# A change to a kernel

A Trainium2 kernel in raw Bass. Each change is traced through the code before it is run; then its result is given, and at the end why.

## The inputs

From the reference program:

~~~python
kernel_name = 'mk_adaln_attn_ffn_d1_seqx_r8_0cfcb1'
~~~

The reference program's inputs, by name, type and shape:

~~~text
x: float32 [8, 128, 128]
cond_1024: float32 [8, 128]
L0_cond_Wx: float32 [128, 128]
L0_cond_Wh: float32 [128, 128]
L0_cond_b: float32 [128]
L0_attn_latent_w: float32 [128, 36]
L0_attn_latent_b: float32 [36]
L0_attn_Wd_w: float32 [16, 128, 36]
L0_attn_Wd_b: float32 [16, 36]
L0_attn_out_w: float32 [576, 128]
L0_attn_out_b: float32 [128]
L0_cond2_conv_b: float32 [128]
L0_cond2_Wp: float32 [128, 128]
L0_cond2_bp: float32 [128]
L0_cond2_Ws: float32 [128, 64]
L0_cond2_bs: float32 [64]
L0_cond2_A_log: float32 [64]
L0_cond2_dt_log: float32 [64]
L0_cond2_Wo: float32 [64, 128]
L0_cond2_bo: float32 [128]
L0_ffn_Wqkv: float32 [6, 128, 3072]
L0_ffn_q_scale: float32 [6, 64]
L0_ffn_k_scale: float32 [6, 64]
L0_ffn_Wo: float32 [6, 1024, 128]
L0_ffn_ln_g: float32 [6, 128]
L0_ffn_ln_b: float32 [6, 128]
L0_ffn_W1: float32 [6, 128, 682]
L0_ffn_b1: float32 [6, 682]
L0_ffn_W2: float32 [6, 341, 128]
L0_ffn_b2: float32 [6, 128]
~~~

## The kernel

This version passes the check below. Parts that the changes do not touch are left out, as marked.

~~~python
from contextlib import ExitStack
import concourse.bass as bass
import numpy as np
from concourse import mybir
ALU = mybir.AluOpType
ACT = mybir.ActivationFunctionType
AX_X = mybir.AxisListType.X
F32 = mybir.dt.float32
BF16 = mybir.dt.bfloat16
F32R = mybir.dt.float32r
I32 = mybir.dt.int32
P = 128
NB = 8
T = 128
D = 128
MASKED = -1e30
AH, AL = 16, 36
# ... lines 18 to 20 left out
INNER = FH * FD
FI = 341
FI_CUTS = [(0, 128), (128, 256), (256, FI)]
HALF = FD // 2
UNITS = DEPTH * NB
PV_CUTS = [(0, 6), (6, 11), (11, 16)]
BANK = 512
TANH_CLAMP = 7.99881172180175781
SMALL_SQ = float(np.float32(0.0004) * np.float32(0.0004))
TANH_N = (-2.76076847742355e-16, 2.00018790482477e-13, -8.60467152213735e-11, 5.12229709037114e-08,
          1.48572235717979e-05, 6.37261928875436e-04, 4.89352455891786e-03)
TANH_Q = (1.19825839466702e-06, 1.18534705686654e-04, 2.26843463243900e-03, 4.89352518554385e-03)
BLOCKS = (TANH_N[0:4], TANH_N[3:7], TANH_Q)
CLEAR = ((0, 0, 0), (0, 2, 5), (0, 3, 8))
UPPER = -4096
REST_BANKS_H, REST_BANK_X = (2, 3), 6
SUM_BANK_X = 4
OWN_BANKS = (5, 7)
# ... lines 39 to 44 stand in the diff
    t = np.arange(T, dtype=np.float32)
    freqs = t[:, None] * inv_freq[None, :]
    base = ((half + 0.4 * FD) / (1.4 * FD)).astype(np.float32)
    power = (t - T // 2) / np.float32(WIN // 2)
    scale = (base[None, :] ** power[:, None]).astype(np.float32)
    cos, sin = np.cos(freqs), np.sin(freqs)
    rot = [np.concatenate(a, 1) for a in (
        (cos * scale, cos * scale), (sin * scale, -sin * scale),
        (cos / scale, cos / scale), (sin / scale, -sin / scale))]
    i, j = np.arange(T)[:, None], np.arange(T)[None, :]
    causal = np.where(i >= j, 0.0, MASKED)
    window = np.where((i < j) | (i > j + WIN), MASKED, 0.0)
    shift = (j == i + 1).astype(np.float32)
    return {
        "rope": np.stack(rot, 1).astype(np.float32),
        "eye": np.eye(P, dtype=np.float32),
        "upto": (i <= j).astype(np.float32),
        "shift": shift,
# ... lines 63 to 70 left out
def program(nc, A, out):
    ctx = ExitStack()
    with ctx:
        def sb(name, shape, dt=F32):
            return ctx.enter_context(nc.sbuf_tensor(name, shape, dt))
        def sem(name):
            return ctx.enter_context(nc.semaphore(name))
        bank = ctx.enter_context(nc.psum_tensor("bank", [P, 8, BANK], F32))
        eye = sb("eye", [P, P])
# ... lines 80 to 118 left out
        X1 = sb("X1", [P, NB, D])
        X = sb("X", [P, NB, D])
        with nc.sbuf_tensor("diag_h", [P, 2, NB, D], F32R) as diag_h, nc.sbuf_tensor(
                "diag_x", [P, 2, NB, D], F32R) as diag_x:
            diag_tiles = [diag_h, diag_x]
# ... lines 124 to 194 left out
        fix_keep = own(1, NB, 3, 10)
        fix_add = in_sq[:, 84 * NB:114 * NB].rearrange("p (n a k) -> p n a k", a=3, k=10)
        fix_trace = sb("fix_trace", [P, NB, 3, 10])
        q_keep = own(1, NB, Q_TERMS)
        q_seq = sb("q_seq", [P, NB, Q_TERMS])
        q_trace = own(0, NB, Q_TERMS)
        h_own = q_trace[:, :, Q_TERMS - 1]
        h_now = sb("h_now", [P, NB])
        den_upper = sb("den_upper", [P, NB])
        den_part = own(1, NB, 2)
        quot_part = sb("quot_part", [P, NB, 2])
        clamped, rc, q0, nq, small_x = (own(0, NB) for _ in range(5))
        q_tmp = sb("q_tmp", [P, 4, NB])
        diag = [tile[:] for tile in diag_tiles]
        tri = [tile[:] for tile in (qT, kT)]
        guess_x = b1[:].rearrange("p a n -> p (a n)")[:, 0:NB * (D + 1)].rearrange("p (n k) -> p n k", k=D + 1)
        x_part = [tile[:].rearrange("p b c -> p (b c)").rearrange("p (t n) -> p t n", n=NB) for tile in (X, X1)]
        w_tmp = qk[:, 0:2, 0:D]
# ... lines 213 to 218 stand in the diff
        in_gate = sem("in_gate")
        in_const = sem("in_const")
        in_w = sem("in_w")
        stored = sem("stored")
        pool_up = sem("pool_up")
        ones_ready = sem("ones_ready")
        xT_pe = sem("xT_pe")
        xT_sb = sem("xT_sb")
        cond_pe = sem("cond_pe")
        cond_ready = sem("cond_ready")
        bp_pe = sem("bp_pe")
        bpc_ready = sem("bpc_ready")
        rnn_const = sem("rnn_const")
        w_split = sem("w_split")
        rnn_op = sem("rnn_op")
        h_ready = sem("h_ready")
        split_h = sem("split_h")
        x_split = sem("x_split")
        guess_placed = sem("guess_placed_h")
# ... lines 238 to 244 stand in the diff
        x_scanned = sem("x_scanned")
        sum_ready = [sem("sum_h"), sem("sum_x")]
        h_made = sem("h_made")
        h_static = sem("h_static")
        own_const = sem("own_const")
        guessed = sem("guessed_x")
        diff_ready = sem("diff_h")
        rest_ready = [sem("rest_h"), sem("rest_x")]
        rest_placed = [sem("rest_placed_h"), sem("rest_placed_x")]
        sum_placed = [sem("sum_placed_h"), sem("sum_placed_x")]
        a_q = sem("a_q")
        a_qT = sem("a_qT")
        a_kv = sem("a_kv")
        a_kvT = sem("a_kvT")
        a_kn = sem("a_kn")
        a_kna = sem("a_kna")
        a_s = sem("a_s")
        a_mx = sem("a_mx")
# ... lines 263 to 272 left out
        a_x1 = sem("a_x1")
        a_kept = sem("a_kept")
# ... lines 275 to 330 left out
        def slots(eng, units, stages, slot):
            def run(i):
                slot(i, i % 2, *(0 <= i - n < units for n in range(stages)), i < units - 1)
            for i in range(4):
                run(i)
            with eng.Fori(2, units // 2 - 1) as pair:
                slot(2 * pair, 0, *[True] * stages, True)
                slot(2 * pair + 1, 1, *[True] * stages, True)
            for i in range(units - 2, units + stages - 1):
                run(i)
        def value(eng, x):
            return x if isinstance(x, int) else eng.snap(x)
        def place(eng, unit):
            return value(eng, unit % NB), value(eng, unit // NB), value(eng, (unit // NB) % 2)
        def one(tile, n):
            return tile[:, n] if isinstance(n, int) else tile[:, bass.ds(n, 1)].rearrange(
# ... lines 347 to 352 left out
        def _(sp):
            sp.dma_start(x_tok[:], A["x"].rearrange("b t c -> t b c")).then_inc(in_x, 16)
            sp.dma_start(eye[:], A["eye"]).then_inc(in_x, 16)
            sp.dma_start(cond[:], A["cond_1024"]).then_inc(in_x, 16)
            sp.dma_start(upto[:], A["upto"]).then_inc(in_x, 16)
            sp.dma_start(wx[:], A["L0_cond_Wx"]).then_inc(in_rnn, 16)
            sp.dma_start(wh[:], A["L0_cond_Wh"]).then_inc(in_rnn, 16)
            sp.dma_start(rnn_b[:], column("L0_cond_b")).then_inc(in_rnn, 16)
            sp.dma_start(masks32[:], A["masks"]).then_inc(in_const, 16)
            sp.dma_start(shift[:], A["shift"]).then_inc(in_const, 16)
            sp.dma_start(rope[:], A["rope"]).then_inc(in_const, 16)
            for n, name in enumerate(("L0_ffn_q_scale", "L0_ffn_k_scale")):
                sp.dma_start(qk_scale[:, n].rearrange("p l d -> p (l d)"),
                             over_rows(A[name].rearrange("l d -> (l d)"), DEPTH * FD)).then_inc(in_const, 16)
            sp.dma_start(wp[:], A["L0_cond2_Wp"]).then_inc(in_const, 16)
            sp.dma_start(conv_b[:], column("L0_cond2_conv_b")).then_inc(in_const, 16)
            sp.dma_start(bp[:], column("L0_cond2_bp")).then_inc(in_const, 16)
            sp.wait_ge(pool_up, 1)
            for at in (0, ODD):
                sp.dma_start(latw[:, at:at + AL], A["L0_attn_latent_w"]).then_inc(in_att, 16)
                sp.dma_start(latb[at:at + AL, :], column("L0_attn_latent_b")).then_inc(in_att, 16)
                sp.dma_start(wd[:, :, at:at + AL],
                             A["L0_attn_Wd_w"].rearrange("(j o) c l -> o c j l", o=2)[at // ODD]).then_inc(in_att, 16)
                sp.dma_start(wdb[at:at + AL, :], A["L0_attn_Wd_b"].rearrange("(j o) l -> o l j", o=2)[at // ODD],
                             allow_slow_non_contiguous=True).then_inc(in_att, 16)
            sp.dma_start(outw[:, 0:4, :], A["L0_attn_out_w"][0:512, :].rearrange("(k p) c -> p k c", p=P)).then_inc(
                in_att, 16)
            sp.dma_start(outw[0:64, 4, :], A["L0_attn_out_w"][512:576, :]).then_inc(in_att, 16)
            sp.dma_start(outb[:], over_rows(A["L0_attn_out_b"], D)).then_inc(in_att, 16)
            sp.dma_start(ws[:], A["L0_cond2_Ws"]).then_inc(in_gate, 16)
            sp.dma_start(bs[:], column("L0_cond2_bs")).then_inc(in_gate, 16)
            sp.dma_start(wo2[:], A["L0_cond2_Wo"]).then_inc(in_gate, 16)
            sp.dma_start(bo2[:], over_rows(A["L0_cond2_bo"], D)).then_inc(in_gate, 16)
            sp.dma_start(gate_z[:, NB * T:NB * T + 1], column("L0_cond2_A_log")).then_inc(in_gate, 16)
            sp.dma_start(gate_z[:, NB * T + 1:NB * T + 2], column("L0_cond2_dt_log")).then_inc(in_gate, 16)
            for src, dst in (("L0_ffn_ln_g", ln_g), ("L0_ffn_ln_b", ln_b)):
                sp.dma_start(dst[:], A[src].rearrange("l c -> c l"), allow_slow_non_contiguous=True).then_inc(in_gate, 16)
            def load_layer(layer, half):
                def row(name):
                    return A[name][bass.ds(layer, 1)]
                for dst, src in (
                    (qkv_w[:, half], row("L0_ffn_Wqkv").rearrange("a c n -> c (a n)")),
                    (o_w[:, half], row("L0_ffn_Wo").rearrange("a (k p) c -> p (a k) c", p=P)),
                    (w1[:, half], row("L0_ffn_W1").rearrange("a c n -> c (a n)")),
                    (b1[:, half], row("L0_ffn_b1").to_broadcast([P, 2 * FI])),
                    (w2[:, half, 0:2], row("L0_ffn_W2")[:, 0:256].rearrange("a (k p) c -> p (a k) c", p=P)),
                    (w2[0:FI - 256, half, 2], row("L0_ffn_W2")[:, 256:FI].rearrange("a p c -> p (a c)")),
# ... lines 400 to 405 stand in the diff
            load_layer(0, 0)
            sp.wait_ge(in_w, LAYER_LOADS)
            load_layer(1, 1)
            for layer in range(2, DEPTH):
                sp.wait_ge(in_w, LAYER_LOADS * layer)
                sp.wait_ge(x_ready, NB * layer)
                load_layer(layer, layer % 2)
            sp.wait_ge(fin_ready, 1)
            sp.dma_start(out.rearrange("b t c -> t b c"), o_fin[:]).then_inc(stored, 16)
            sp.wait_ge(stored, 16)
        @block.gpsimd
        def _(pool):
            for tile in (f_add[:], rest_seq, fix_add):
                pool.memset(tile, 0.0)
            pool.memset(xT[:, T:T + 2, :], 0.0)
            pool.memset(offset[:, 0:1], -OFFSET)
            pool.memset(offset[:, 1:2], OFFSET)
# ... lines 423 to 445 left out
            pool.tensor_copy(eye16[:], eye[:])
# ... lines 447 to 454 left out
            for layer in range(DEPTH):
                for n in range(2):
                    pool.tensor_tensor(rope_l[:, layer, 2 * n:2 * n + 2, :], rope[:, 2 * n:2 * n + 2, :],
                                       qk_scale[:, n, layer, :].unsqueeze(1).to_broadcast([P, 2, FD]), ALU.mult)
            pool.wait_ge(cond_ready, 1)
            for k in range(NB):
                pool.tensor_scalar(conv_w[:, k, :], wp[:], condT[:, k:k + 1], None, ALU.mult)
            def triangle(n, src, half, done):
                rows = slice(4 * half, 4 * half + 4)
                pool.tensor_tensor(tri[n][:, rows, :], upto[:].unsqueeze(1).to_broadcast([P, 4, D]),
                                   src[:, rows].unsqueeze(2).to_broadcast([P, 4, D]), ALU.mult).then_inc(done, 1)
            def place_sums_x(half, count):
                rows = slice(4 * half, 4 * half + 4)
                src = guess_x[:, rows, 1:]
                pool.wait_ge(guessed, count)
                pool.tensor_tensor(adds[1][:, rows, :, 1], src,
                                   offset[:, 0:1].unsqueeze(2).to_broadcast([P, 4, D]), ALU.add)
                pool.tensor_scalar(adds[1][:, rows, :, 2], src, -1.0, OFFSET, ALU.mult, ALU.add).then_inc(
                    sum_placed[1], 1)
            def diagonal(n, d, half, values, done):
# ... lines 475 to 483 stand in the diff
            pool.tensor_scalar(minus_eye, eye[:], -1.0, None, ALU.mult).then_inc(rnn_const, 1)
# ... lines 485 to 503 stand in the diff
                for half in range(2):
                    diagonal(0, 0, half, part[:, 0, 4 * half:4 * half + 4], diag_upper_h)
                pool.tensor_copy(hT[:, bass.ds(t, 1), :].rearrange("p a n -> p (a n)"), h_now[:]).then_inc(h_ready, 1)
                diagonal(0, 1, 1, part[:, 1, 4:8], diag_lower_h[1])
# ... lines 508 to 520 stand in the diff
            pool.tensor_copy(hT[:, T, :], h_now[:]).then_inc(h_ready, 1)
            pool.wait_ge(in_att, IN_ATT)
            pool.wait_ge(xT_pe, 2)
            pool.tensor_tensor(x_tok[:], x_tok[:], outb[:].unsqueeze(1).to_broadcast([P, NB, D]),
                               ALU.add).then_inc(pool_up, 1)
            def keep(i, par, new, mid, old, ahead):
                if mid:
                    pool.wait_ge(a_x1, value(pool, i))
                    pool.tensor_copy(one(X1, value(pool, i - 1)), x1s[:, 1 - par, :]).then_inc(a_kept, 1)
            slots(pool, NB, 3, keep)
            def slot(i, par, new, score, mid, old, ahead):
                def link(ins, semaphore, count):
                    ins.then_inc(semaphore, 1)
                    pool.wait_ge(semaphore, count)
                i = value(pool, i)
                def chunk(c):
                    pool.wait_ge(rot_ready, four + (c + 1))
                    if score:
# ... lines 539 to 549 left out
                    pool.tensor_tensor(heads_of(qk[:, c, :], 8), heads_of(qk[:, c, :], 8),
                                       rs[:, c, :].unsqueeze(2).to_broadcast([P, 8, FD]),
# ... lines 552 to 555 left out
                    link(pool.tensor_tensor(rstd[:, 0:1], mv[:, 1:2], eps[:], ALU.add), ln_link, i - 1)
                    pool.tensor_tensor(rstd[:, 1:2], rstd[:, 0:1], halfs[:, 0:1], ALU.pow).then_inc(rstd_ready, 1)
                    pool.tensor_tensor(xmb[:, par, :], xm[:, par, :], one(b2, half), ALU.add).then_inc(xmb_ready, 1)
                if new:
                    twelve = value(pool, 12 * i)
                    four = value(pool, 4 * i)
                    for c in range(4):
                        chunk(c)
                if mid:
                    norm()
            slots(pool, UNITS, 4, slot)
        @block.scalar
        def _(act):
            act.wait_ge(xT_pe, 2)
            act.copy(xT[:, 0:T, 4:8].rearrange("c t b -> c b t"), heads_of(bank[:, 1, :], 4, T)).then_inc(xT_sb, 1)
            act.wait_ge(bp_pe, 1)
            act.activation(bpc[:], bank[:, 3, 0:1], ACT.Identity, bias=bp[:], scale=1.0).then_inc(bpc_ready, 1)
            def lower_h():
# ... lines 574 to 584 stand in the diff
                               bank[:, SUM_BANK_X, :].rearrange("p (n k) -> p n k", k=D), ACT.Identity,
                               bias=offset[:, 1:2], scale=1.0).then_inc(guessed, 1)
            def place_guess_h(half, count):
                act.wait_ge(sum_ready[0], count)
                act.activation(adds[0][:, 4 * half:4 * half + 4, :, 1], bank[:, half, :].rearrange("p (n k) -> p n k", k=D),
                               ACT.Identity, bias=offset[:, 0:1], scale=1.0).then_inc(guess_placed, 1)
            def place_minus_h(count):
                act.wait_ge(diff_ready, count)
                act.activation(adds[0][:, 0:4, :, 2], bank[:, 0, :].rearrange("p (n k) -> p n k", k=D),
                               ACT.Identity, bias=offset[:, 1:2], scale=-1.0).then_inc(minus_placed[0], 1)
            def place_rests_x(half, count):
                act.wait_ge(rest_ready[1], count)
                act.copy(adds[1][:, 4 * half:4 * half + 4, :, 0],
                         bank[:, REST_BANK_X, :].rearrange("p (n i) -> p n i", i=D)).then_inc(rest_placed[1], 1)
            def place_rests_h(half, count):
                act.wait_ge(rest_ready[0], count)
                for m in range(2):
                    rows = slice(4 * half + 2 * m, 4 * half + 2 * m + 2)
                    act.copy(adds[0][:, rows, :, 0],
                             bank[:, REST_BANKS_H[half], 2 * m * D:2 * m * D + 2 * D].rearrange(
                                 "p (n i) -> p n i", i=D)).then_inc(rest_placed[0], 1)
            act.wait_ge(in_x, 64)
# ... lines 607 to 621 stand in the diff
                lower_h()
                place_minus_h(counts[0])
                place_rests_h(0, counts[0])
                act.wait_ge(sum_placed[1], counts[1])
# ... lines 626 to 635 stand in the diff
                four = value(act, 4 * i)
                two = value(act, 2 * i)
                def exp(n, sub):
                    act.wait_ge(a_sub, sub)
                    act.activation(prob[:, 1024 * n:1024 * n + 1024], prob[:, 1024 * n:1024 * n + 1024], ACT.Exp,
                                   scale=float(D // AH) ** -0.5).then_inc(a_exp, 1)
                def probs(c):
                    act.wait_ge(a_pT, four + (c - 3))
                    act.copy(probT[:, 4 * c:4 * c + 4, :], heads_of(bank[:, 4 + c % 2, :], 4, T)).then_inc(a_pTe, 1)
                if new:
                    act.wait_ge(a_kv, i + 1)
                    act.activation(kvT[:, par, :], bank[0:ODD + AL, 7, 0:T], ACT.Identity, bias=latb[:],
                                   scale=1.0).then_inc(a_kvT, 1)
                if mid:
                    exp(1, two)
                if new:
                    act.wait_ge(a_kn, i + 1)
                    act.copy(kv_aug[:, par, 0:AL], bank[:, 7, T:T + AL]).then_inc(a_kna, 1)
# ... lines 654 to 664 left out
                if old:
                    b = value(act, i - 2)
                    act.wait_ge(g_proj, b + 1)
                    act.activation(one(gate_zb, b), bank[0:SN, 0, 0:T], ACT.Identity, bias=bpc[0:SN, :], scale=1.0)
                    act.activation(one(gate_u, b), bank[0:SN, 0, T:2 * T], ACT.Identity, bias=bs[:], scale=1.0)
                    act.activation(one(gate_c, b), bank[SN:2 * SN, 0, 0:T], ACT.Tanh, bias=bpc[SN:2 * SN, :],
                                   scale=1.0).then_inc(g_pre, 1)
# ... lines 672 to 683 left out
            act.activation(gate_e[:], gate_e[:], ACT.Exp, scale=-1.0).then_inc(g_a, 1)
# ... lines 685 to 693 left out
            def slot(i, par, new, score, mid, old, ahead):
# ... lines 695 to 707 left out
                def exp(n, sub):
                    act.wait_ge(s_sub, sub)
                    act.activation(prob[:, 1024 * n:1024 * n + 1024], prob[:, 1024 * n:1024 * n + 1024], ACT.Exp,
                                   scale=8.0).then_inc(s_exp, 1)
# ... lines 712 to 714 left out
                def turned(c):
                    act.wait_ge(qkT_ready, four + (c - 3))
                    dst = (qT, kT)[c % 2]
                    h = 4 * (c // 2)
                    act.copy(dst[:, h:h + 4, :], heads_of(bank[:, 4 + c % 2, :], 4, T)).then_inc(qkT_copied, 1)
# ... lines 720 to 726 left out
                if old:
                    layer = place(act, i - 3)[1]
                    act.wait_ge(xnT_ready, i - 2)
                    act.activation(xnT[:], bank[:, 6, 0:T], ACT.Identity, scale=ln_g[:, bass.ds(layer, 1)],
                                   bias=ln_b[:, bass.ds(layer, 1)]).then_inc(xnT_copied, 1)
# ... lines 732 to 764 left out
                if ahead:
                    shifted(i + 1, 1 - par)
                if new:
                    values(1)
                act.wait_ge(warm_ready, two + 2)
                act.activation(warm[:, 1:2], warm[:, 0:1], ACT.Exp).then_inc(warm_ready, 1)
            bring(0, 0)
            shifted(0, 0)
            act.copy(warm[:], eye[:, 0:2]).then_inc(warm_ready, 1)
            act.wait_ge(warm_ready, 1)
            slots(act, UNITS, 4, slot)
        @block.vector
        def _(dve):
            dve.memset(ones_row[:], 1.0).then_inc(ones_ready, 1)
            dve.wait_ge(xT_pe, 1)
            dve.tensor_copy(xT[:, 0:T, 0:4].rearrange("c t b -> c b t"), heads_of(bank[:, 0, :], 4, T)).then_inc(xT_sb, 1)
            dve.wait_ge(cond_pe, 1)
# ... lines 782 to 787 stand in the diff
            dve.wait_ge(own_const, 1)
            dve.memset(f_keep[:, :, 1, 0:1], 1.0)
            dve.memset(fix_keep[:, :, 1, 0:1], 1.0)
            for link in (2, 3):
                dve.memset(fix_keep[:, :, :, link:10:3], 1.0)
            dve.memset(q_keep[:, :, 1:Q_TERMS - 1], 1.0).then_inc(own_const, 1)
            dve.wait_ge(own_const, 2)
            count = [0]
            def step(ins):
                count[0] += 1
                ins.then_inc(rnn_op, 1)
                return count[0]
            def after(n):
                dve.wait_ge(rnn_op, n)
            def upper(dst, src):
                return step(dve.tensor_scalar(dst.bitcast(I32), src.bitcast(I32), UPPER, None, ALU.bitwise_and))
            def tt(dst, a, b, op):
                return step(dve.tensor_tensor(dst, a, b, op))
            def open_step(this):
                dve.wait_ge(h_made, this)
                dve.tensor_copy(h_now[:], h_own).then_inc(h_static, 1)
                for m in range(2):
                    rows = slice(2 * m, 2 * m + 2)
                    dve.tensor_tensor(tri[0][:, rows, :], upto[:].unsqueeze(1).to_broadcast([P, 2, D]),
                                      h_own[:, rows].unsqueeze(2).to_broadcast([P, 2, D]), ALU.mult).then_inc(
# ... lines 813 to 816 left out
            def difference_h(half, count):
                sums_ = bank[:, half, :].rearrange("p (n k) -> p n k", k=D)
                dst = bank[:, REST_BANKS_H[half], :].rearrange("p (n k) -> p n k", k=D)
                placed = adds[0][:, 4 * half:4 * half + 4, :, 1]
                dve.wait_ge(guess_placed, count)
                dve.tensor_scalar(dst[:, :, 0:1], sums_[:, :, 0:1], -1.0, OFFSET, ALU.mult, ALU.add)
                dve.scalar_tensor_tensor(out=dst[:, :, 1:], in0=sums_[:, :, 0:D - 1], scalar=-OFFSET, in1=placed[:, :, 1:],
# ... lines 824 to 829 left out
            def products(dst, a, b):
                return tt(dst, a.unsqueeze(3).to_broadcast([P, a.shape[1], 2, 2]),
                          b.unsqueeze(2).to_broadcast([P, a.shape[1], 2, 2]), ALU.mult)
            def tanh():
                xc, big, q0_big, xt = (q_tmp[:, n, :] for n in range(4))
                cells = [P, NB, 3, 3]
                n_x = step(dve.tensor_scalar(clamped, pre, TANH_CLAMP, -TANH_CLAMP, ALU.min, ALU.max))
                n_x = step(dve.tensor_scalar(xc, pre, TANH_CLAMP, -TANH_CLAMP, ALU.min, ALU.max))
                after(n_x)
                one_, other = (a.unsqueeze(2).unsqueeze(3).to_broadcast(cells) for a in (clamped, xc))
# ... lines 840 to 843 left out
                n_f = step(dve.tensor_tensor_scan(
                    f_guess.rearrange("p n a k -> p (n a k)"), f_keep.rearrange("p n a k -> p (n a k)"),
                    f_add[:].rearrange("p n a k -> p (n a k)"), 0.0, ALU.mult, ALU.add))
                n_b = step(dve.tensor_scalar(big, z, SMALL_SQ, None, ALU.is_ge))
# ... lines 848 to 850 left out
                n_s = step(dve.scalar_tensor_tensor(out=small_x, in0=big, scalar=0.0, in1=pre, op0=ALU.is_equal,
# ... lines 852 to 859 left out
                n_rc = step(dve.reciprocal(rc, den))
# ... lines 861 to 867 left out
                n_p = tt(rest_seq.rearrange("p n k -> p (n k)").rearrange("p (n m c) -> p n m c", n=NB, c=3)[:, :, :, 1:3],
                         f_part[:].rearrange("p (n k) c -> p n (k c)", n=NB).unsqueeze(3).to_broadcast([P, NB, 18, 2]),
                         z_part.unsqueeze(2).to_broadcast([P, NB, 18, 2]), ALU.mult)
                after(n_xt)
                n_nq = step(dve.scalar_tensor_tensor(out=nq, in0=xt, scalar=-1.0, in1=rc, op0=ALU.mult, op1=ALU.mult))
# ... lines 873 to 875 left out
                n_r = step(dve.tensor_reduce(links[:, :, :, 0], rest_seq.rearrange("p (m k) c -> p m k c", k=3), AX_X, ALU.add))
                after(n_nq)
                n_h = upper(quot_part[:, :, 0], nq)
                n_g = tt(links[:, :, :, 1:3], high.rearrange("p n a k -> p (n a) k").unsqueeze(3).to_broadcast([P, 3 * NB, 3, 2]),
                         signs[:].unsqueeze(1).unsqueeze(1).to_broadcast([P, 3 * NB, 3, 2]), ALU.mult)
# ... lines 881 to 883 left out
                n_t = step(dve.tensor_tensor_scan(
# ... lines 885 to 908 left out
            after(upper(x_part[0], xT[:, 0:T, :]))
            dve.tensor_tensor(x_part[1], xT[:, 0:T, :], x_part[0], ALU.subtract).then_inc(x_split, 1)
            open_step(1)
            with dve.Fori(0, T) as t:
                count[0] = 0
                this, two = value(dve, t + 1), value(dve, 2 * t)
                counts = [value(dve, two + n) for n in (1, 2, 3, 4)]
# ... lines 916 to 921 left out
                placed_x(counts[0])
                fold(1, 0, 4)
                for half in range(2):
                    difference_h(half, counts[half])
                placed_x(counts[1])
# ... lines 927 to 932 left out
                step(dve.tensor_scalar(xw[:], sum_x, rnn_b[:], None, ALU.add))
# ... lines 934 to 936 left out
                after(step(fold(0, 6, 8)))
# ... lines 938 to 940 left out
            def maxima(n, ready, done_max, done_sub, count):
                scores = bank[:, 2:4, :].rearrange("p a (h t) -> p (a h) t", t=T)
                dve.wait_ge(ready, count + 1)
                dve.tensor_reduce(mx[:, n, :], scores, AX_X, ALU.max).then_inc(done_max, 1)
                dve.wait_ge(done_max, count + 1)
                dve.tensor_tensor(prob[:, 1024 * n:1024 * n + 1024].rearrange("p (h t) -> p h t", t=T), scores,
                                  mx[:, n, :].unsqueeze(2).to_broadcast([P, 8, T]), ALU.subtract).then_inc(done_sub, 1)
            def latent(i, par, new, mid, old, ahead):
                i = value(dve, i)
                if new:
                    for c in (0, 1):
                        dve.wait_ge(a_q, 2 * i + (c + 1))
                        dve.tensor_tensor(qT[0:ODD + AL, 4 * c:4 * c + 4, :], heads_of(bank[0:ODD + AL, c, :], 4, T),
                                          wdb[:, 4 * c:4 * c + 4].unsqueeze(2).to_broadcast([ODD + AL, 4, T]),
                                          ALU.add).then_inc(a_qT, 1)
                    maxima(0, a_s, a_mx, a_sub, 2 * i)
                if mid:
                    for c in (0, 1):
# ... lines 959 to 963 left out
                        dve.tensor_tensor(att[:, 8 * c * AL:8 * (c + 1) * AL].rearrange("p (h d) -> p h d", d=AL),
                                          y[:, :, 0:AL], rd.unsqueeze(2).to_broadcast([P, 8, AL]),
# ... lines 966 to 968 left out
                if mid:
                    j = value(dve, i - 1)
                    dve.wait_ge(a_o, i)
                    if not (isinstance(i, int) and i < 3):
# ... lines 973 to 997 left out
            for c in (0, 1):
                dve.wait_ge(g_out, c + 1)
                dve.tensor_tensor(X[:, 4 * c:4 * c + 4, :], heads_of(bank[:, c, :], 4, D),
                                  bo2[:].unsqueeze(1).to_broadcast([P, 4, D]), ALU.add).then_inc(x_ready, NB // 2)
            def slot(i, par, new, score, mid, old, ahead):
# ... lines 1003 to 1007 left out
                def rotate(c):
# ... lines 1009 to 1012 left out
                    for n, dst in ((0, rot_c), (1, rot_s)):
                        table = rope_l[:, bass.ds(layer, 1), 2 * (c % 2) + n, :]
                        ins = dve.tensor_tensor(heads_of(dst[:, c % 2, :], 8), head, table.to_broadcast([P, 8, FD]),
# ... lines 1016 to 1018 left out
                def normalise(c):
# ... lines 1020 to 1026 left out
                    dve.tensor_tensor(heads_of(att[:, a * FD:b * FD], b - a), o[:, :, 0:FD],
                                      rd.unsqueeze(2).to_broadcast([P, b - a, FD]), ALU.mult).then_inc(att_ready, 1)
# ... lines 1029 to 1043 left out
                if old:
                    batch_k, _, half_k = place(dve, i - 3)
                    bias = one(b1, half_k)
                    count = value(dve, 2 * i - 5)
                    dve.wait_ge(hg_ready, count)
                    dve.tensor_tensor(gate_in[:], bank[:, 7, 0:FI], bias[:, FI:2 * FI], ALU.add).then_inc(gate_ready, 1)
                    dve.wait_ge(hg_ready, count + 1)
# ... lines 1051 to 1075 left out
            slots(dve, UNITS, 4, slot)
# ... lines 1077 to 1080 left out
        def _(pe):
            pe.wait_ge(in_x, 64)
            for half in range(2):
                for b in range(4):
                    ins = pe.transpose(bank[:, half, b * T:(b + 1) * T], x_tok[:, 4 * half + b, :], eye[:])
                ins.then_inc(xT_pe, 1)
            pe.transpose(bank[:, 2, 0:NB], cond[:], eye[0:NB, 0:NB]).then_inc(cond_pe, 1)
            pe.wait_ge(in_const, IN_CONST)
            pe.matmul(bank[:, 3, 0:1], wp[:], conv_b[:], start=True, stop=True).then_inc(bp_pe, 1)
            def times(dst, n, w, d, a, b, start, stop):
                return pe.matmul(dst, w_part[:, n, w], diag[n][:, d, a:b, :].rearrange("p n k -> p (n k)"),
                                 start=start, stop=stop or n == 0, skip_group_check=n == 0)
            def sums_x(half, count):
                pe.wait_ge(tri_x, count)
                pe.matmul(bank[:, SUM_BANK_X, :], wx[:], tri[1][:, 4 * half:4 * half + 4, :].rearrange("p n k -> p (n k)"),
                          start=True, stop=True).then_inc(sum_ready[1], 1)
            def offset_h():
                for half in range(2):
                    pe.matmul(bank[:, half, :], offset16[:, 0:D], offset16[:, D:], start=True, stop=True,
                              skip_group_check=True)
            def sums_h(half, a, b):
# ... lines 1102 to 1116 stand in the diff
            pe.wait_ge(w_split, 2)
            pe.wait_ge(rnn_const, 3)
            pe.wait_ge(xT_sb, 2)
            pe.wait_ge(h_static, 1)
            pe.wait_ge(bpc_ready, 1)
            for bnk in REST_BANKS_H:
                pe.matmul(bank[:, bnk, :], eye[:], x_tok[:, 0:4, :].rearrange("p n k -> p (n k)"), start=True, stop=True)
# ... lines 1124 to 1136 stand in the diff
                ins.then_inc(sum_ready[0], 1)
                pe.wait_ge(tri_h_second, this)
                sums_h(1, 4, 8).then_inc(sum_ready[0], 1)
                sums_x(0, counts[2])
                for half in range(2):
                    pe.wait_ge(diff_ready, counts[half])
                    pe.wait_ge(diag_upper_h, counts[half])
                    for w in range(2):
                        times(bank[:, REST_BANKS_H[half], :], 0, w, 0, 4 * half, 4 * half + 4, False, False)
                for half in range(2):
                    pe.wait_ge(diag_lower_h[half], this)
                    for w in range(2):
                        ins = times(bank[:, REST_BANKS_H[half], :], 0, w, 1, 4 * half, 4 * half + 4, False, w == 1)
                    ins.then_inc(rest_ready[0], 1)
# ... lines 1151 to 1162 stand in the diff
                ins.then_inc(done, 1)
            def prob_block(h):
                return 1024 * (h // 8) + 512 * (h % 2) + P * (h % 8 // 2)
            def probs_transposed(c, done):
                for m in range(4):
                    at = prob_block(4 * c + m)
                    ins = pe.transpose(bank[:, 4 + c % 2, m * T:(m + 1) * T], prob[:, at:at + P], eye[:])
                ins.then_inc(done, 1)
            def mask(which):
                for bnk in (2, 3):
                    pe.matmul(bank[:, bnk, :], eye16[:], masks[:, which, :], start=True, stop=True)
            def scores(n, q, k, width, done):
                for m in range(4):
                    for odd in (0, 1):
                        rows = slice(64 * odd, 64 * odd + width)
                        ins = pe.matmul(bank[:, 2 + odd, m * T:(m + 1) * T], q[rows, 4 * n + m, :], k(rows, 4 * n + m),
                                        start=False, stop=True, skip_group_check=True)
                ins.then_inc(done, 1)
            def latent(i, par, new, mid, old, ahead):
                later = not isinstance(i, int) or i >= 3
# ... lines 1183 to 1192 left out
                def all_scores(n):
# ... lines 1194 to 1197 left out
                    scores(n, qT, lambda rows, m: kvT[rows, par, :], AL, a_s)
                if new:
                    hb = hT[:, 1:, bass.ds(i, 1)].rearrange("c t a -> c (t a)")
# ... lines 1201 to 1213 left out
                    pe.transpose(bank[:, 7, T:T + ODD + AL], kvT[:, par, :], eye[0:ODD + AL, 0:ODD + AL]).then_inc(
# ... lines 1215 to 1220 left out
                if old:
# ... lines 1222 to 1224 left out
                    pe.transpose(bank[:, 1, 0:T], x1s[:, par, :], eye[:]).then_inc(a_x1T, 1)
# ... lines 1226 to 1244 left out
                                  start=(tap == 0), stop=(tap == NB - 1))
                    pe.matmul(bank[0:SN, 0, T:2 * T], ws[:], x1T[:, par, NB - 1:], start=True,
                              stop=True).then_inc(g_proj, 1)
                if new:
                    all_scores(1)
                if mid:
                    pe.wait_ge(a_norm, two)
                    transposed(bank[:, 4, :], att, 0, 3, a_zT)
                    pe.transpose(bank[:, 5, 0:T], att[:, 384:512], eye[:])
                    pe.transpose(bank[0:64, 5, T:2 * T], att[:, 512:576], eye[:]).then_inc(a_zT, 1)
                if mid:
                    pe.wait_ge(a_zTe, two)
                    for m in range(5):
                        rows = slice(0, P if m < 4 else 64)
                        ins = pe.matmul(bank[:, 6, 0:D], attT[rows, m, :], outw[rows, m, :], start=(m == 0), stop=(m == 4))
                    ins.then_inc(a_o, 1)
            pe.wait_ge(in_att, IN_ATT)
            pe.wait_ge(in_gate, IN_GATE)
# ... lines 1263 to 1268 stand in the diff
            pe.wait_ge(g_y, 1)
            for half in range(2):
                for b in range(4):
                    ins = pe.matmul(bank[:, half, b * D:(b + 1) * D], gate_c[:, 4 * half + b, :], wo2[:],
                                    start=True, stop=True)
                ins.then_inc(g_out, 1)
            def turn(unit, par):
                pe.wait_ge(xs_ready, unit + 1)
                pe.transpose(bank[:, 4, 0:T], xs[:, par, :], eye[:]).then_inc(xT_ready, 1)
            def slot(i, par, new, score, mid, old, ahead):
                first = isinstance(i, int) and i <= 3
                i = value(pe, i)
                four = value(pe, 4 * i)
                two = value(pe, 2 * i)
                if new:
                    _, layer, half = place(pe, i)
                    pe.wait_ge(in_w, LAYER_LOADS * layer + LAYER_LOADS)
                    w = one(qkv_w, half)
# ... lines 1287 to 1318 left out
                def all_scores(n):
                    pe.wait_ge(qkT_copied, four + (2 * n - 2))
                    scores(n, qT, lambda rows, m: kT[rows, m, :], FD, s_ready)
# ... lines 1322 to 1349 left out
                def attention_out():
                    wo_j = o_w[:, bass.ds(place(pe, i - 2)[2], 1)]
# ... lines 1352 to 1358 left out
                def turn_hidden():
                    pe.wait_ge(mul_ready, i - 2)
                    for m, (a, b) in enumerate(FI_CUTS):
                        ins = pe.transpose(bank[0:b - a, 7, m * T:(m + 1) * T], hg[:, a:b], eye[:])
# ... lines 1363 to 1370 left out
                if old:
                    half_k = place(pe, i - 3)[2]
                    w1_k, w2_k = one(w1, half_k), w2[:, bass.ds(half_k, 1)]
# ... lines 1374 to 1380 left out
                if old:
                    pe.wait_ge(xn_ready, i - 2)
                    pe.transpose(bank[:, 6, 0:T], xn[:], eye[:]).then_inc(xnT_ready, 1)
# ... lines 1384 to 1417 left out
                if ahead:
                    if score and not mid:
                        pe.wait_ge(qkT_copied, four - 1)
                    turn(i + 1, 1 - par)
# ... lines 1422 to 1430 left out
            turn(0, 0)
            slots(pe, UNITS, 4, slot)
# ... lines 1433 to 1438 left out
def kernel(**inputs):
# ... lines 1440 to 1445 left out
    for name, a in given.items():
        arrays[f"in_{name}"] = a
        aps[name] = nc.dram_tensor(f"in_{name}", a.shape, mybir.dt.from_np(a.dtype), kind="ExternalInput").ap()
    out = nc.dram_tensor("out_0", _OUT[0], F32, kind="ExternalOutput").ap()
    program(nc, aps, out)
    return run_bass_kernel_spmd(nc, [arrays], core_ids=[0]).results[0]["out_0"]
~~~

## The check

Each version is built for the chip and then run in the instruction-level simulator with its race detector on. The run must end, and the outputs must be finite and agree with the reference within bounds. A version can fail by a data race, a semaphore race, a deadlock, NaN or inf, wrong values, a read of memory that it has not written, or a refusal by the build. The simulator fills memory that was never written with NaN and refuses most reads of bytes that still belong to an earlier tile.

## Change 1, to the kernel above

~~~diff
--- before.py
+++ after.py
@@ -39,6 +39,7 @@
 Q_TERMS = 7
 OFFSET = 12.0
 LINKS = 3 * D - 1
+RING = 4
 def constants():
     half = np.arange(0, FD, 2, dtype=np.float32)
     inv_freq = (1.0 / 10000.0 ** (half / FD)).astype(np.float32)
@@ -213,6 +214,7 @@
         minus_eye = qk[:, 2, 0:P]
         adds = [qkv_w[:, n, :].rearrange("p (n i c) -> p n i c", n=NB, c=3) for n in range(2)]
         chain = [qkv_w[:, n, :].rearrange("p (n i) -> p n i", n=NB) for n in range(2)]
+        ring = nc.dram_tensor('diag_ring', (RING, P, 2, NB, D), F32, kind='Internal').ap()
         in_x = sem("in_x")
         in_rnn = sem("in_rnn")
         in_att = sem("in_att")
@@ -238,7 +240,10 @@
         minus_placed = [sem("minus_placed_h%d" % half) for half in range(2)]
         diag_upper_h = sem("diag_upper_h")
         diag_lower_h = [sem("diag_lower_h%d" % half) for half in range(2)]
-        diag_x_ready = [sem("diag_upper_x"), sem("diag_lower_x")]
+        diag_x_ready = [sem("diag_x%d" % half) for half in range(2)]
+        diag_x_clear = sem("diag_x_clear")
+        diag_x_sent = sem("diag_x_sent")
+        ring_clear = sem("ring_clear")
         tri_h_first = sem("tri_h_first")
         tri_h_second = sem("tri_h_second")
         tri_x = sem("tri_x")
@@ -400,6 +405,37 @@
                     (b2[:, half], row("L0_ffn_b2").to_broadcast([P, D])),
                 ):
                     sp.dma_start(dst, src).then_inc(in_w, 16)
+            def send_diagonals_x(step, slot):
+                for d in range(2):
+                    src = x_part[d][:, step, :] if isinstance(step, int) else x_part[d][:, bass.ds(step, 1), :].rearrange(
+                        "p a n -> p (a n)")
+                    dst = bass.AP(ring.tensor, (slot * P * 2 + d) * NB * D, [[2 * NB * D + 1, P], [D, NB], [1, 1]])
+                    sp.dma_start(dst, src.unsqueeze(2), allow_slow_non_contiguous=True).then_inc(diag_x_sent, 16)
+            def bring_diagonals_x(slot, half):
+                rows = slice(4 * half, 4 * half + 4)
+                sp.dma_start(diag[1][:, :, rows, :].bitcast(F32), ring[slot][:, :, rows, :]).then_inc(diag_x_ready[half], 16)
+            sp.wait_ge(diag_x_clear, 1)
+            for slot in range(RING):
+                sp.dma_start(ring[slot], diag[1].bitcast(F32)).then_inc(ring_clear, 16)
+            sp.wait_ge(x_split, 1)
+            sp.wait_ge(ring_clear, 16 * RING)
+            for slot in range(RING):
+                if slot:
+                    sp.wait_ge(diag_x_sent, 32 * slot)
+                send_diagonals_x(slot, slot)
+            for half in range(2):
+                bring_diagonals_x(0, half)
+            sp.wait_ge(rest_ready[1], 1)
+            bring_diagonals_x(1, 0)
+            with sp.Fori(0, T // RING) as turn:
+                for u in range(RING):
+                    t = RING * turn + u
+                    sp.wait_ge(rest_ready[1], value(sp, 2 * t + 2))
+                    bring_diagonals_x((u + 1) % RING, 1)
+                    sp.wait_ge(rest_ready[1], value(sp, 2 * t + 3))
+                    bring_diagonals_x((u + 2) % RING, 0)
+                    sp.wait_ge(diag_x_sent, value(sp, 32 * t + 32 * RING))
+                    send_diagonals_x(value(sp, (t + RING) % T), u)
             sp.wait_ge(h_ready, T + 1)
             sp.wait_ge(rest_placed[1], 2 * T + 2)
             sp.wait_ge(sum_placed[1], 2 * T + 2)
@@ -475,9 +511,6 @@
                 rows = slice(4 * half, 4 * half + 4)
                 pool.tensor_tensor(diag[n][:, d, rows, :], eye[:].unsqueeze(1).to_broadcast([P, 4, D]),
                                    values.unsqueeze(2).to_broadcast([P, 4, D]), ALU.mult).then_inc(done, 1)
-            def lower_x(m, half):
-                return x_part[1][:, m, 4 * half:4 * half + 4] if isinstance(m, int) else x_part[1][
-                    :, bass.ds(m, 1), 4 * half:4 * half + 4].rearrange("p a n -> p (a n)")
             def at_step(m):
                 return xT[:, bass.ds(m, 1), :].rearrange("p a n -> p (a n)")
             pool.wait_ge(in_x, 64)
@@ -485,19 +518,13 @@
             pool.wait_ge(xT_sb, 2)
             for half in range(2):
                 triangle(1, xT[:, 0, :], half, tri_x)
-            pool.wait_ge(x_split, 1)
-            for half in range(2):
-                diagonal(1, 1, half, lower_x(0, half), diag_x_ready[1])
             place_sums_x(0, 1)
             place_sums_x(1, 2)
             for half in range(2):
                 triangle(1, xT[:, 1, :], half, tri_x)
-            pool.wait_ge(rest_ready[1], 1)
-            diagonal(1, 1, 0, lower_x(1, 0), diag_x_ready[1])
             with pool.Fori(0, T) as t:
                 this, two = value(pool, t + 1), value(pool, 2 * t)
                 counts = [value(pool, two + n) for n in (1, 2, 3, 4)]
-                around, beyond = (value(pool, (t + n) % T) for n in (1, 2))
                 pool.wait_ge(h_static, this)
                 triangle(0, h_now[:], 1, tri_h_second)
                 pool.wait_ge(split_h, this)
@@ -508,13 +535,9 @@
                 pool.wait_ge(guess_placed, counts[1])
                 pool.tensor_tensor(adds[0][:, 4:8, :, 2], adds[0][:, 4:8, :, 1],
                                    signs[:, 1:2].unsqueeze(2).to_broadcast([P, 4, D]), ALU.mult).then_inc(minus_placed[1], 1)
-                pool.wait_ge(rest_ready[1], counts[1])
-                diagonal(1, 1, 1, lower_x(around, 1), diag_x_ready[1])
                 pool.wait_ge(x_scanned, this)
                 place_sums_x(0, counts[2])
                 place_sums_x(1, counts[3])
-                pool.wait_ge(rest_ready[1], counts[2])
-                diagonal(1, 1, 0, lower_x(beyond, 0), diag_x_ready[1])
                 for half in range(2):
                     triangle(1, at_step(value(pool, t + 2)), half, tri_x)
             pool.wait_ge(h_static, T + 1)
@@ -574,11 +597,6 @@
                 for n in range(4):
                     ins = act.activation(diag[0][:, 1, n, :], eye[:], ACT.Copy, scale=part[:, 1, n:n + 1])
                 ins.then_inc(diag_lower_h[0], 1)
-            def diagonals_x(m_step, half):
-                for m in range(4 * half, 4 * half + 4):
-                    scale = x_part[0][:, m_step, m:m + 1] if isinstance(m_step, int) else x_part[0][:, bass.ds(m_step, 1), m]
-                    ins = act.activation(diag[1][:, 0, m, :], eye[:], ACT.Copy, scale=scale)
-                ins.then_inc(diag_x_ready[0], 1)
             def take_sums_x(half, count):
                 act.wait_ge(sum_ready[1], count)
                 act.activation(guess_x[:, 4 * half:4 * half + 4, 1:],
@@ -607,15 +625,12 @@
             act.wait_ge(rnn_const, 2)
             act.wait_ge(x_split, 1)
             for half in range(2):
-                diagonals_x(0, half)
                 take_sums_x(half, half + 1)
             place_rests_x(0, 1)
             place_rests_x(1, 2)
-            diagonals_x(1, 0)
             with act.Fori(0, T) as t:
                 this, two = value(act, t + 1), value(act, 2 * t)
                 counts = [value(act, two + n) for n in (1, 2, 3, 4)]
-                around, beyond = (value(act, (t + n) % T) for n in (1, 2))
                 place_guess_h(0, counts[0])
                 place_guess_h(1, counts[1])
                 act.wait_ge(split_h, this)
@@ -626,10 +641,8 @@
                 take_sums_x(0, counts[2])
                 place_rests_h(1, counts[1])
                 take_sums_x(1, counts[3])
-                diagonals_x(around, 1)
                 act.wait_ge(x_scanned, this)
                 place_rests_x(0, counts[2])
-                diagonals_x(beyond, 0)
                 place_rests_x(1, counts[3])
             def latent(i, par, new, mid, old, ahead):
                 i = value(act, i)
@@ -782,6 +795,7 @@
             dve.tensor_copy(condT[:], bank[:, 2, 0:NB]).then_inc(cond_ready, 1)
             dve.wait_ge(cond_ready, 1)
             dve.tensor_copy(h_own, condT[:]).then_inc(h_made, 1)
+            dve.memset(diag[1].rearrange("p a n k -> p (a n k)").bitcast(F32), 0.0).then_inc(diag_x_clear, 1)
             dve.memset(f_keep, 0.0)
             dve.memset(fix_keep, 0.0)
             dve.memset(q_keep, 0.0).then_inc(own_const, 1)
@@ -1102,15 +1116,15 @@
                 return pe.matmul(bank[:, half, (a - 4 * half) * D:(b - 4 * half) * D], wh[:],
                                  tri[0][:, a:b, :].rearrange("p n k -> p (n k)"), start=False, stop=True,
                                  skip_group_check=True)
-            def rests_x(half, count):
+            def rests_x(half, count, landed):
                 a, b = 4 * half, 4 * half + 4
                 at = bank[:, REST_BANK_X, :]
                 rows = at.rearrange("p (n k) -> p n k", k=D)
                 pe.wait_ge(guessed, count)
                 pe.matmul(rows, eye[:], guess_x[:, a:b, 0:D], start=True, stop=False)
                 pe.matmul(rows, minus_eye, guess_x[:, a:b, 1:], start=False, stop=False)
+                pe.wait_ge(diag_x_ready[half], landed)
                 for d in range(2):
-                    pe.wait_ge(diag_x_ready[d], count)
                     times(at, 1, 0, d, a, b, False, False)
                     ins = times(at, 1, 1, d, a, b, False, d == 1)
                 ins.then_inc(rest_ready[1], 1)
@@ -1124,13 +1138,14 @@
             sums_x(0, 1)
             pe.wait_ge(guessed, 1)
             sums_x(1, 2)
-            rests_x(0, 1)
+            rests_x(0, 1, 16)
             pe.wait_ge(rest_placed[1], 1)
-            rests_x(1, 2)
+            rests_x(1, 2, 16)
             offset_h()
             with pe.Fori(0, T) as t:
                 this, two = value(pe, t + 1), value(pe, 2 * t)
                 counts = [value(pe, two + n) for n in (1, 2, 3, 4)]
+                landed = value(pe, 16 * t + 32)
                 for m in range(2):
                     pe.wait_ge(tri_h_first, counts[m])
                     ins = sums_h(0, 2 * m, 2 * m + 2)
@@ -1151,12 +1166,12 @@
                 pe.wait_ge(guessed, counts[2])
                 sums_x(1, counts[3])
                 pe.wait_ge(rest_placed[1], counts[1])
-                rests_x(0, counts[2])
+                rests_x(0, counts[2], landed)
                 pe.wait_ge(guess_placed, counts[1])
                 pe.wait_ge(minus_placed[0], this)
                 offset_h()
                 pe.wait_ge(rest_placed[1], counts[2])
-                rests_x(1, counts[3])
+                rests_x(1, counts[3], landed)
             def transposed(dst, src, cols, n, done):
                 for m in range(n):
                     ins = pe.transpose(dst[:, m * T:(m + 1) * T], src[:, cols + m * P:cols + (m + 1) * P], eye[:])
@@ -1263,6 +1278,7 @@
             pe.wait_ge(pool_up, 3)
             pe.wait_ge(h_ready, T + 1)
             pe.wait_ge(bpc_ready, 1)
+            pe.wait_ge(diag_x_ready[0], 16 * T + 32)
             pe.wait_ge(rest_placed[1], 2 * T + 2)
             pe.wait_ge(tri_h_first, 2 * T + 2)
             slots(pe, NB, 3, latent)
~~~

### Trace

1. Hunks in order.
- `RING = 4`.
- New DRAM tensor `ring` of shape (4, P, 2, NB, D).
- Semaphores: `diag_x_ready` is now per half. `diag_x_clear`, `diag_x_sent` and `ring_clear` are new.
- SP: clears the ring, sends diagonals from `x_part` to the ring, brings them into `diag[1]`, and gains a loop of 32 trips by 4.
- Pool: loses `lower_x`, its `diagonal(1, 1, ...)` calls, one `x_split` wait and three `rest_ready[1]` waits.
- ACT: loses `diagonals_x`.
- DVE: gains a memset of `diag[1]`.
- PE: `rests_x` waits once on `diag_x_ready[half]` for `landed`. One more wait, 16*T+32, precedes the latent slots.

2. Is the DRAM pattern right? Offset `(slot*P*2 + d)*NB*D` with steps `[2*NB*D+1, P], [D, NB]` gives p*2048 + d*1024 + n*128 + p. That is element (p, d, n, p) of a slot, the diagonal. The largest index stays inside the slot. The off-diagonals come from the zeroed `diag[1]`: the DVE memset, then `sp.wait_ge(diag_x_clear, 1)`. The first sends follow `ring_clear` at 64, the sum of all four clears. The SBUF source keeps partitions in dim 0, and `bitcast(F32)` means no cast on an HWDGE queue. The pattern is legal by the printed rules.

3. Are the values unchanged? The upper part has 12 low bits masked and the lower part is the remainder. The raw bits go into an F32R tile through the F32 view. The remainder has at most 12 significant bits, so the former conversion should have left it alone. Whether the builder objects to an F32R operand filled by DMA, the Trainium skill does not say; no printed line shows a refusal.

4. Counts for half 0. The brings are slot 0 (16), slot 1 after `rest_ready[1]` reaches 1 (32), then one per t. PE needs 16 for step 0 and `16*t + 32` for step t+1. At t=0 it needs 32, the slot 1 bring. At t=127 it needs 2064, while the last bring makes 2080, matched by the added `16 * T + 32`. Each bring waits for `rest_ready[1]` at 2t+3, which PE reaches only after consuming the previous one. One DMA per semaphore is in flight, so no mixed completions.

5. Counts for half 1. Slot 0 gives 16. At t the bring of slot (u+1)%4 waits for 2t+2, the matmul of step t, half 1. It makes 16t+32, which PE waits for. At t=127 this is 2064. The wait also protects `diag[1]` from overwriting under the matmul: the increment rides the last matmul, and matmuls complete in program order.

6. Could a ring slot be read before it lands? Initial sends wait 32, 64, 96, so slots 0 to 2 are in before the first brings. At t=0 SP waits for 128, so slot 3 is in before t=1 brings it. Step 4 is sent into slot 0 at t=0. The wait at t=1 is 160, and slot 0 is brought at t=2. At t=64 the wait is 2176 against 2176 issued. No later send can fill an earlier one's count.

7. Could a slot be overwritten while being read? At t the send goes to slot t%4. Its half 1 bring landed before `rest_ready[1]` reached 2t+2, and half 0 earlier. Both orders go through PE back to SP, so that hazard is absent.

8. Deadlock? SP at t=127 waits for 257. PE issues counts[2] = 257 in its last trip once half 0 of step 128 (wrapped to step 0, slot 0) landed at t=126. Then half 1 landed at the top of t=127. No cycle shows.

9. Waits removed with the Pool blocks. `triangle(1, ...)` still follows `place_sums_x(1, counts[3])`, whose `guessed` wait implies that both sums matmuls read the old triangle. ACT's `take_sums_x` rewrites `guess_x` after `sum_ready[1]`, issued by PE after the `rests_x` of that half. Pool's former read of `guess_x` is ordered through `tri_x`. Bank 6 remains guarded by `rest_placed[1]`. These hold.

10. The new source reads: who overwrites them later? `x_part` is a view of `(X, X1)`. Formerly its readers were ACT and Pool, whose program order and counts covered them. Now SP DMAs read it. At t=127, SP waits for `diag_x_sent` 4192, then issues `send_diagonals_x(130... )`. Correction: (127+4)%128 = 3, so step 3 goes to slot 3. Those two DMAs read elements 24 to 31 of each partition in X and X1, and bring the count to 4224.

11. Which line waits for 4224? The waits on `diag_x_sent` are the initial 32*slot and the loop's value, at most 4192. After the loop SP waits for `h_ready`, `rest_placed[1]` and `sum_placed[1]`, then `load_layer(0, 0)`. The semaphore is new, so no left-out line can name it. PE's new wait covers `diag_x_ready[0]`, whose last bring was issued before these sends; it says nothing about them.

12. Who writes these bytes? Pool's `keep` with i=1 does `pool.tensor_copy(one(X1, value(pool, i - 1)), x1s[...])`, writing all 128 elements of `X1[:, 0]`, bytes 96 to 127 of the partition included. Its wait is `a_x1`. That chain runs back to PE, which waited on `h_ready`, `bpc_ready`, `diag_x_ready[0]`, `rest_placed[1]`, `tri_h_first`. None follows completion of the last sends. DVE's later `X[:, 0:4]` write has the same gap.

13. Could queue order close it? The Trainium skill's DMA page says DMAs through one engine are not ordered and only the full completion semaphore orders them. The X1 write does not wait on `in_w` in the printed lines. In simulated time the sends probably end well before the copy, yet no edge exists.

14. Similarly, SP's last bring (slot 1, half 0, t=127) is unwaited by SP when `load_layer(0, 0)` starts. Whether a weight tile shares `diag_x` bytes is in left-out lines, so this stays open.

15. Weighing: counts, patterns and the ring handover hold. The certain missing edge is the final pair of wrapped sends reading X and X1, against Pool's and DVE's later writes. It exists on every schedule as an unordered read and write, so the race detector is expected to report it. Values would likely be right, since the last bytes are unused. The remaining doubt is how the detector treats an old DMA read.

Verdict before the run: it fails with a data race (chance of passing: 25 in 100).

### Result

The version failed with a data race.

~~~text
RaceCondition: Single-core race (core 0)
WRITE(X1) without proper synchronization with prior op READ(X1) that updates diag_x_sent to 4224, but this WRITE only waited on diag_x_sent >= 4192. The prior op is SDMA packets on HWDGE queue of SP (qSPDynamicHW) engines 0,1,2,3,4,5,6,7,8,9,10,11,12,13,14,15 (#560 on engine 0).
Prior Instruction I-237 :  SP DMACopy out=[dt.float32@diag_ring_set+787456:[[2049, 128], [128, 8], [1, 1]]] in=[dt.float32@X1_set:R[SP_tmp_235][[1024, 128], [1, 8], [1, 1]]] queue=qSPDynamicHW mode=Copy oob_is_err=True cce_op=AluOpType.bypass single_packet=False ant_dge_precooked=True  update:S[diag_x_sent]+=16
Current Instruction I-452 :  PL TensorCopy wait:S[a_x1]>=1 out=[dt.float32@X1_set:[[1024, 128], [1, 128]]] in=[dt.float32@x1s_set:[[256, 128], [1, 128]]]  update:S[a_kept]++1
~~~

## Trying a fix

Steps 10 to 12 found this: I-237 is the wrapped send raising `diag_x_sent` to 4224, and I-452 is `keep` writing `X1` with only 4192 inherited. PE must wait for 4224 before `latent`, covering `X` too. SP likewise needs step 14's bring complete before loading weights.

~~~diff
--- before.py
+++ after.py
@@ -437,4 +437,5 @@
                     sp.wait_ge(diag_x_sent, value(sp, 32 * t + 32 * RING))
                     send_diagonals_x(value(sp, (t + RING) % T), u)
+            sp.wait_ge(diag_x_ready[0], 16 * T + 32)
             sp.wait_ge(h_ready, T + 1)
             sp.wait_ge(rest_placed[1], 2 * T + 2)
@@ -1280,4 +1281,5 @@
             pe.wait_ge(bpc_ready, 1)
             pe.wait_ge(diag_x_ready[0], 16 * T + 32)
+            pe.wait_ge(diag_x_sent, 32 * T + 32 * RING)
             pe.wait_ge(rest_placed[1], 2 * T + 2)
             pe.wait_ge(tri_h_first, 2 * T + 2)
~~~

The count is 128 from the first four steps plus 4096 from the loop, exactly 4224. PE holds it before any latent matmul, so `a_x1` and `g_out` carry it to the `X1` and `X` writes. Both new waits concern transfers that SP has already issued or issues without needing the latent phase, so no cycle arises. The remaining risk is a write in left-out lines that reaches old `diag_x` or `X` bytes without following PE. Chance of passing: 86 in 100.

The patched version passed the check.

The run confirms that PE's wait for 4224 closes the gap; a chip was not tried. The cause's "SP likewise needs" is unproven: it guesses that a weight tile shares `diag_x` bytes. If none does, that wait only adds order. Direct waits in Pool and DVE before their writes are another place to mend.

## Why change 1 failed

Deciding rule, from the Trainium skill: a DMA is known to be finished only at its full completion count. Before the change, Pool itself and ACT read these parts, and their own program and semaphores covered the reads.

To the reported pair likely only the checker objects: a late read could spoil only ring slot 3, which no later bring reads, and the DMA writes nothing to `X1`. Not run on a chip.

The trace in hindsight. The forecast of a data race was right. Steps 10 to 12 decided it. Step 10's "`send_diagonals_x(130... )`" is wrong, since 127 + 4 = 131; the step then corrects itself to 3. The other counts recompute: 2064, 2080, 257, 2176, and bytes 96 to 127. The message confirms steps 11 and 12 for `X1`. The link from `a_x1` back to PE rested on left-out lines. The doubt of step 3 (F32R filled by DMA) is settled for the build and simulator, because the patched version passes with it unchanged. Step 14 stays open: the patched version waits for the last bring before the layer loads, so its pass does not show whether they share bytes.

To carry over. When a compute read is replaced by prefetching DMAs that run ahead of the loop, compare the final semaphore total with the largest value waited for, and find who next overwrites the source, even if the last prefetches are unused.
